# A change to a kernel

A Trainium2 kernel in raw Bass. Each change is traced through the code before it is run; then its result is given, and at the end why.

## The inputs

From the reference program:

~~~python
kernel_name = 'mk_conv_preact_d1_conv_nhwc16_r2_6c1e6b'
_drawn_inputs = setup_inputs
def setup_inputs(seed: int=0):
    np.random.seed(seed)
    _w = jnp.asarray
    def _rec_inputs():
        import jax
        import jax.numpy as jnp
        _gk = jax.random.key(seed)
        x = -0.0002928 + 1 * jax.random.normal(jax.random.fold_in(_gk, 1), (8, 256, 32, 16), jnp.float32)
        return x
    x = _rec_inputs()
    def _L0_conv_setup():
        import jax, jax.numpy as jnp
        import numpy as np
        B, S, C_IN, M = (8, 256, 32, 16)
        C_OUT, N_HEADS = (32, 8)
        C_H = C_OUT * N_HEADS
        def _mv_linear(x, W, b):
            return jnp.einsum('oc,bscm->bsom', W, x) + b[None, None, :, None]
        key = jax.random.key(seed)
        ks = jax.random.split(key, 9)
        scale = 0.02
        return {'x': jax.random.normal(ks[0], (B, S, C_IN, M), dtype=jnp.float32), 'Wq': jax.random.normal(ks[1], (C_H, C_IN), dtype=jnp.float32) * scale, 'bq': jnp.zeros((C_H,), dtype=jnp.float32), 'Wk': jax.random.normal(ks[2], (C_H, C_IN), dtype=jnp.float32) * scale, 'bk': jnp.zeros((C_H,), dtype=jnp.float32), 'Wv': jax.random.normal(ks[3], (C_H, C_IN), dtype=jnp.float32) * scale, 'bv': jnp.zeros((C_H,), dtype=jnp.float32), 'Wo': jax.random.normal(ks[4], (C_OUT, C_H), dtype=jnp.float32) * scale, 'bo': jnp.zeros((C_OUT,), dtype=jnp.float32)}
    _L0_conv_all = _L0_conv_setup()
    _L0_conv_in = {k: v for k, v in _L0_conv_all.items() if k in ('Wq', 'bq', 'Wk', 'bk', 'Wv', 'bv', 'Wo', 'bo')}
    del _L0_conv_all
    return {'x': x, 'L0_conv_Wq': _L0_conv_in['Wq'], 'L0_conv_bq': _L0_conv_in['bq'], 'L0_conv_Wk': _L0_conv_in['Wk'], 'L0_conv_bk': _L0_conv_in['bk'], 'L0_conv_Wv': _L0_conv_in['Wv'], 'L0_conv_bv': _L0_conv_in['bv'], 'L0_conv_Wo': _L0_conv_in['Wo'], 'L0_conv_bo': _L0_conv_in['bo']}
def setup_inputs(seed=0):
    import zlib
    import numpy as np
    out = dict(_drawn_inputs(seed))
    spreads = {'L0_conv_bq': (0.0, 0.388),
     'L0_conv_bk': (0.0, 0.338),
     'L0_conv_bv': (0.0, 0.1),
     'L0_conv_bo': (0.0, 0.1)}
    factors = {'L0_conv_Wq': 8.0, 'L0_conv_Wk': 3.111}
    for name, (base, spread) in spreads.items():
        noise = np.random.default_rng([zlib.crc32(name.encode()), seed]).standard_normal(out[name].shape)
        drawn = base * np.exp(spread * noise) if base else spread * noise
        out[name] = jnp.asarray(drawn.astype(out[name].dtype))
    for name, factor in factors.items():
        out[name] = (out[name] * factor).astype(out[name].dtype)
    return out
~~~

## The kernel

This version passes the check below. Parts that the changes do not touch are left out, as marked.

~~~python
import numpy as np
from contextlib import ExitStack
import concourse.bass as bass
from concourse import mybir
B, S, C, M = 8, 256, 32, 16
CH = 256
G = 8
P = 128
Q = P // C
T = M // Q
SC = S // P
HC = CH // P
PER_GROUP = S * C * (M // G)
EPS = 1e-5
NP = 3
ST = NP * (C + 1)
DIAG = 0
SAME = DIAG + C
MEAN = SAME + P
PICK = MEAN + 2 * P
ONES = PICK + M
LOMASK = ONES + C
OWN = LOMASK + 1
NCONST = OWN + Q
STEADY = dict(
    column_sums=1, gram=1, y01_product=2, a_columns=3, y23_product=4, variance=5, weights=7, sum_rows=7,
    t01_product=9, tb_product=10, mean=10, t23_product=11,
    invert=1, read_gram=2, read_acc=2, sum_diagonal=4, read_a=4, read_variance=6, read_y23=6, sum_groups=8,
    read_weights=9, read_t01=10, read_mean=11, read_tb=11, read_t23=13, high_part=13,
    read_y01=4,
)
FIRST = dict(
    t01_first=3, t23_first=5, tb_first=3, sum_rows_2=2, mean_2=3, column_sums=0, gram=7, variance=10,
    sum_rows=11, mean=12, t01_product=13, tb_product=14, t23_product=15,
    read_t01_first=4, read_t23_first=7, high_first=7, read_tb_first=6, sum_groups_2=2, read_mean_2=4, invert=0,
    read_gram=7, sum_diagonal=8, read_variance=11, sum_groups=12, read_mean=13, read_t01=14, read_tb=15,
    read_t23=15, high_part=15,
)
LAST = dict(
    column_sums=0, a_columns=3, weights=8, y01_product=2, y23_product=6,
    invert=0, read_acc=3, read_a=5, read_weights=11, read_y23=10,
    read_y01=8,
)
def shape_constants():
    p = np.arange(P)
    k = np.zeros((P, NCONST), np.float32)
    k[p, DIAG + p % C] = 1.0
    k[:, SAME:SAME + P] = (p[:, None] // (2 * C) == p[None, :] // (2 * C)) / PER_GROUP
    for hf in range(2):
        rows = (p // C) % 2 == hf
        k[rows, MEAN + hf * P:MEAN + (hf + 1) * P] = -1.0 / (PER_GROUP * C)
    for m in range(M):
        k[C * (m % Q) + m // Q, PICK + m] = 1.0
    k[:, ONES:ONES + C] = 1.0
    k[1:2 * C:2, LOMASK] = -1.0
    k[NP * C + 1, LOMASK] = -1.0
    k[p, OWN + p // C] = 1.0
    return k
def build(nc, x_rows, x_cols, wq_stack, wk_rep, bk_rep, wv, wo, bv, bo_rep, consts, y_cols):
    f32 = mybir.dt.float32
    f32r = mybir.dt.float32r
    ALU = mybir.AluOpType
    ACT = mybir.ActivationFunctionType
    AX = mybir.AxisListType
    NS = 4
    NE = 2 * Q
    LEAD = 1
    AHEAD = 3
    ctx = ExitStack()
    with ctx:
        def sb(name, shape, dt=f32):
            return ctx.enter_context(nc.sbuf_tensor(name, shape, dt))
        def bank(name):
            return ctx.enter_context(nc.psum_tensor(name, [P, 512], f32))
        def sem(name):
            return ctx.enter_context(nc.semaphore(name))
# ... lines 77 to 96 left out
        gram = sb("gram", [P, T, C + 1])
# ... lines 98 to 125 left out
        bx = bank("bx")
        by = bank("by")
        bz = bank("bz")
# ... lines 129 to 154 left out
        t01_mm = sem("t01_mm")
        t23_mm = sem("t23_mm")
        tb_mm = sem("tb_mm")
        t01_done = sem("t01_done")
        t23_done = sem("t23_done")
        tb_done = sem("tb_done")
# ... lines 161 to 171 left out
        a_done = sem("a_done")
# ... lines 173 to 177 left out
        beff_done = sem("beff_done")
        wblk_done = sem("wblk_done")
        y01_mm = sem("y01_mm")
        y23_mm = sem("y23_mm")
        y01_read = sem("y01_read")
        y23_read = sem("y23_read")
        y_stored = sem("y_stored")
        def after(eng, s, count):
            if count > 0:
                eng.wait_ge(s, count)
        def rows_of(eng, j):
            eng.wait_ge(xs_loaded[j], 16)
            return xs[:, j]
        diag_m = k_sb[:, DIAG:DIAG + C]
        same_m = k_sb[:, SAME:SAME + P]
        pick_m = k_sb[:, PICK:PICK + M]
        own_m = k_sb[:, OWN:OWN + Q]
        ones_m = k_sb[:, ONES:ONES + C]
        def slots(first, last):
            return FIRST if first else LAST if last else STEADY
        block = ctx.enter_context(nc.Block())
        @block.sync
        def _(sp):
            def load_rows(j):
                sp.dma_start(xs[:, j], x_rows[j]).then_inc(xs_loaded[j], 16)
            def load_cols(j):
                sp.dma_start(xT[:, j], x_cols[j]).then_inc(xT_loaded[j], 16)
            def stack_up(j, side, first=False):
                after(sp, scores, M * (j - 1))
                sp.wait_ge(hi_done, j + 1)
                def high(q):
                    part = t_parts[C * q:C * q + C, j % 2, 0, None, 0:T, :].to_broadcast([C, 2, T, CH])
                    sp.dma_start(stack[0:2 * C, side, q, :, :].bitcast(f32), part.bitcast(f32)
                                 ).then_inc(stacked[side][q], 16)
                def low(q):
                    sp.dma_start(stack[2 * C:3 * C, side, q, :, :].bitcast(f32),
                                 t_parts[C * q:C * q + C, j % 2, 1, 0:T, :].bitcast(f32)).then_inc(stacked[side][q], 16)
                def bias(part):
                    dst = stack[NP * C:NP * C + 2, side] if part == 0 else stack[NP * C + 2:ST, side]
                    src = t_parts[0:2 * M, j % 2, 0, T, :] if part == 0 else t_parts[0:M, j % 2, 1, T, :]
                    sp.dma_start(dst.bitcast(f32), src.bitcast(f32)).then_inc(bias_stacked[side], 16)
                if first:
                    high(0)
                    bias(0)
                    sp.wait_ge(parts_done, j + 1)
                    low(0)
                    bias(1)
                    for q in range(1, Q):
                        high(q)
                        low(q)
                else:
                    for q in range(Q):
                        high(q)
                    bias(0)
                    sp.wait_ge(parts_done, j + 1)
                    bias(1)
                    for q in range(Q):
                        low(q)
            def store(j):
                sp.wait_ge(y01_read, j + 1)
                sp.wait_ge(y23_read, j + 1)
                sp.dma_start(y_cols[j], yb[:, :, :]).then_inc(y_stored, 16)
            load_rows(0)
            load_rows(1)
            stack_up(0, 0, first=True)
            load_rows(2)
            load_cols(0)
            load_rows(3)
            for b in range(B):
                if b + 1 < B:
                    stack_up(b + 1, (b + 1) % 2)
                    load_cols(b + 1)
                if b + 4 < B:
                    load_rows(b + 4)
                if b >= 2:
                    store(b - 2)
            store(B - 2)
            for h, done in enumerate((y01_read, y23_read)):
                sp.wait_ge(done, B)
                sp.dma_start(y_cols[B - 1, :, 2 * h:2 * h + 2, :], yb_end[:, 2 * h:2 * h + 2, :]
                             ).then_inc(y_stored, 16)
            sp.wait_ge(y_stored, 16 * (B + 1))
        @block.tensor
        def _(pe):
            def sum_rows(j):
                src = rows_of(pe, j)
                after(pe, vare_done, j)
                for ch in range(SC):
                    for hf in range(2):
                        k = 2 * ch + hf
                        mm = nc.tensor.matmul(bx[C * k:C * k + C, 0:CH], ones_m,
                                              src[:, ch, 8 * hf:8 * hf + 8, :].rearrange("p m c -> p (m c)"),
                                              start=True, stop=True)
                mm.then_inc(part_mm, 1)
            def mean(j):
                pe.wait_ge(part_done, j + 1)
                for hf in range(2):
                    mm = nc.tensor.matmul(bx[:, 4 * hf:4 * hf + 4], k_sb[:, MEAN + P * hf:MEAN + P * hf + P],
                                          part[:, :], start=True, stop=True)
                mm.then_inc(mean_mm, 1)
            def gram_of(j):
                pe.wait_ge(mean_done, j + 1)
                pe.wait_ge(centred, j + 1)
                if j == 0:
                    pe.wait_ge(centred_by_dve, 1)
                    pe.wait_ge(set_zeros, 1)
                for t in range(T):
                    for ch in range(SC):
                        for q in range(Q):
                            mm = nc.tensor.matmul(bx[C * q:C * q + C, (C + 1) * t:(C + 1) * (t + 1)],
                                                  xc[:, ch, Q * t + q, 0:C], xc[:, ch, Q * t + q, :],
                                                  start=(ch == 0), stop=(ch == SC - 1))
                mm.then_inc(gram_mm, 1)
            def variance(j):
                pe.wait_ge(gram_done, j + 1)
                pe.wait_ge(trace_done, j + 1)
                nc.tensor.matmul(bx[:, 0:T], same_m, trace[:, :], start=True, stop=True).then_inc(var_mm, 1)
            def t_product(j, first, done, dst=bz):
                pe.wait_ge(gblk_done, j + 1)
                if first == 0:
                    after(pe, t23_done, j)
                    after(pe, y23_read, j - 3)
                elif dst is bz:
                    pe.wait_ge(t01_done, j + 1)
                for i in range(2):
                    mm = nc.tensor.matmul(dst[:, CH * i:CH * i + CH],
                                          gblk[:, first + i].rearrange("p q c -> p (q c)"), wk_sb[:, :],
                                          start=True, stop=True)
                mm.then_inc(done, 1)
            def tb_product(j):
                pe.wait_ge(sblk_done, j + 1)
                after(pe, beff_done, j - 2)
                nc.tensor.matmul(by[0:2 * M, 0:CH], sblk[:, :, :, :].rearrange("p k q t -> p (k q t)"), wk_sb[:, :],
                                 start=True, stop=True).then_inc(tb_mm, 1)
            def score(b, p, side):
                pe.wait_ge(stacked[side][p % Q], 32 * (b // 2 + 1))
                pe.wait_ge(bias_stacked[side], 32 * (b // 2 + 1))
                n = M * b + p
                after(pe, exped, n - NS + 1)
                for h in range(HC):
                    mm = nc.tensor.matmul(s_bank[p % NS][:, CH * h:CH * h + CH], wq_st[:, P * h:P * h + P],
                                          stack[:, side, p % Q, p // Q, :], start=True, stop=True)
                mm.then_inc(scores, 1)
            def column_sums(b, t):
                pe.wait_ge(inverted, T * b + t + 1)
                if t == 0:
                    after(pe, acc_read, b)
                for h in range(HC):
                    for q in range(Q):
                        mm = nc.tensor.matmul(acc[C * q:C * q + C, 0:CH], recip[:, t, q, h, :],
                                              e_sb[:, (Q * t + q) % NE, h, :],
                                              start=(t == 0 and h == 0), stop=(t == T - 1 and h == HC - 1))
                mm.then_inc(summed, 1)
            def a_columns(j):
                pe.wait_ge(acc_read, j + 1)
                pe.wait_ge(tb_done, min(j + 3, B))
                for h in range(HC):
                    mm = nc.tensor.matmul(by[:, M * h:M * h + M], a_sb[:, P * h:P * h + P], pick_m,
                                          start=True, stop=True)
                mm.then_inc(a_mm, 1)
            def weights(j):
                pe.wait_ge(ws_done, j + 1)
                for h in range(HC):
                    for q in range(Q):
                        nc.tensor.matmul(by[C * q:C * q + C, 0:T * C], wv_sb[:, h, :], ws[:, h, :, q, :],
                                         start=(h == 0), stop=(h == HC - 1))
                for h in range(HC):
                    mm = nc.tensor.matmul(by[:, P:P + M], wobv[:, h].rearrange("p q c -> p (q c)"), aT[:, h, :],
                                          start=(h == 0), stop=(h == HC - 1))
                mm.then_inc(w_mm, 1)
            def y_product(j, side, first, done, dst=bz):
                pe.wait_ge(wblk_done, j + 1)
                pe.wait_ge(xcT_done, j + 1)
                if first == 0:
                    pe.wait_ge(t23_done, min(j + 4, B))
                    if j > B - 4:
                        pe.wait_ge(y01_read, j)
                        pe.wait_ge(y23_read, j)
                elif dst is bz:
                    pe.wait_ge(y01_read, j + 1)
                else:
                    pe.wait_ge(y23_read, j)
                for i in range(2):
                    mm = nc.tensor.matmul(dst[:, S * i:S * i + S],
                                          wblk[:, first + i].rearrange("p q c -> p (q c)"),
                                          xcT[:, side, first + i, :], start=True, stop=True)
                mm.then_inc(done, 1)
            def element(b):
                first, last = b == 0, b == B - 1
                at = slots(first, last)
                side = b % 2
                sums, stat, nxt, out, fin = b + 3 < B, b + 2 < B, b + 1 < B, b >= 1, b >= 2
                for p in range(M):
                    if p + AHEAD < M:
                        score(b, p + AHEAD, side)
                    elif nxt:
                        score(b + 1, p + AHEAD - M, 1 - side)
                    if first and p == at["t01_first"]:
                        t_product(1, 0, t01_mm)
                    if first and p == at["sum_rows_2"]:
                        sum_rows(2)
                    if out and p == at["column_sums"]:
                        column_sums(b - 1, T - 1)
                    if first and p == at["t23_first"]:
                        t_product(1, 2, t23_mm)
                    if first and p == at["mean_2"]:
                        mean(2)
                    if first and p == at["tb_first"]:
                        tb_product(1)
                    if stat and p == at["gram"]:
                        gram_of(b + 2)
                    if out and p == at["a_columns"]:
                        a_columns(b - 1)
                    if p % Q == at["column_sums"] and p >= Q:
                        column_sums(b, p // Q - 1)
                    if fin and p == at["y01_product"]:
                        y_product(b - 2, side, 0, y01_mm)
                    if stat and p == at["variance"]:
                        variance(b + 2)
                    if fin and p == at["y23_product"]:
                        y_product(b - 2, side, 2, y23_mm, dst=bx if last else bz)
                    if out and p == at["weights"]:
                        weights(b - 1)
                    if sums and p == at["sum_rows"]:
                        sum_rows(b + 3)
                    if stat and p == at["t01_product"]:
                        t_product(b + 2, 0, t01_mm)
                    if sums and p == at["mean"]:
                        mean(b + 3)
                    if stat and p == at["tb_product"]:
                        tb_product(b + 2)
                    if stat and p == at["t23_product"]:
                        t_product(b + 2, 2, t23_mm)
            pe.wait_ge(k_loaded, 16)
            sum_rows(0)
            mean(0)
            gram_of(0)
            variance(0)
            sum_rows(1)
            pe.wait_ge(w_loaded, 16 * 7)
            t_product(0, 0, t01_mm)
            mean(1)
            tb_product(0)
            t_product(0, 2, t23_mm, dst=s_bank[0])
            gram_of(1)
            variance(1)
            pe.wait_ge(set_dve, 2)
# ... lines 425 to 436 left out
        def _(dve):
            def sum_groups(j):
                dve.wait_ge(part_mm, j + 1)
                nc.vector.tensor_reduce(part[:, :], bx[:, 0:CH].rearrange("p (g e) -> p g e", g=G // 2),
                                        op=ALU.add, axis=AX.X).then_inc(part_done, 1)
            def read_mean(j):
                dve.wait_ge(mean_mm, j + 1)
                after(dve, centred, j)
                nc.vector.tensor_copy(nm[:, :], bx[:, 0:G])
                means = bx[:, 0:G].rearrange("p (t k) -> p t k", k=2)
                for k in range(2):
                    rows = slice(2 * C * k, 2 * C * (k + 1))
                    last = nc.vector.tensor_copy(nmT[rows, bass.ds(j, 1), :], means[rows, None, :, k])
                last.then_inc(mean_done, 1)
            def read_gram(j):
                dve.wait_ge(gram_mm, j + 1)
                after(dve, sblk_done, j)
                nc.vector.tensor_copy(gram[:, :, :].rearrange("p t c -> p (t c)"),
                                      bx[:, 0:T * (C + 1)]).then_inc(gram_done, 1)
            def sum_diagonal(j):
                dve.wait_ge(diag_done, j + 1)
                nc.vector.tensor_reduce(trace[:, :], gdiag[:, :, :], op=ALU.add, axis=AX.X).then_inc(trace_done, 1)
            def read_variance(j):
                dve.wait_ge(var_mm, j + 1)
                nc.vector.tensor_scalar(vare[:, :], bx[:, 0:T], EPS, None, ALU.add).then_inc(vare_done, 1)
                dve.wait_ge(vare_done, j + 1)
                nc.vector.reciprocal(rs2[:, :], vare[:, :]).then_inc(var_done, 1)
            def read_t(j, first, ready, done, src=bz):
                dve.wait_ge(ready, j + 1)
                dve.wait_ge(sblk_done, j + 1)
                after(dve, parts_done, j)
                for i in range(2):
                    last = nc.vector.scalar_tensor_tensor(t_sb[:, first + i, :], bk_sb[:, :],
                                                          ssum[:, first + i:first + i + 1],
                                                          src[:, CH * i:CH * i + CH], ALU.mult, ALU.add)
                last.then_inc(done, 1)
            def read_tb(j):
                dve.wait_ge(tb_mm, j + 1)
                after(dve, parts_done, j)
                nc.vector.scalar_tensor_tensor(t_sb[0:2 * M, T, :], bk_sb[0:2 * M, :], rows_all[0:2 * M, :],
                                               by[0:2 * M, 0:CH], ALU.mult, ALU.add).then_inc(tb_done, 1)
            def high_part(j):
                dve.wait_ge(t23_done, j + 1)
                dve.wait_ge(tb_done, j + 1)
                nc.vector.tensor_copy(t_parts[:, j % 2, 0].rearrange("p t n -> p (t n)"),
                                      t_sb[:, :, :].rearrange("p t n -> p (t n)")).then_inc(hi_done, 1)
            def maximum(b, p):
                dve.wait_ge(scores, M * b + p + 1)
                nc.vector.tensor_reduce(negmax[:, p % NS, :],
                                        s_bank[p % NS][:, :].rearrange("p (h n) -> p h n", h=HC),
                                        op=ALU.max, axis=AX.X, negate=True).then_inc(maxed, 1)
            def invert(b, t):
                dve.wait_ge(exped, M * b + Q * (t + 1))
                nc.vector.reciprocal(recip[:, t, :, :, t], rowsum[:, t % 2, :, :]).then_inc(inverted, 1)
            def read_acc(j):
                dve.wait_ge(summed, T * (j + 1))
                after(dve, a_mm, j)
                nc.vector.tensor_copy(a_sb[:, :], acc[:, 0:CH]).then_inc(acc_read, 1)
            def read_a(j):
                dve.wait_ge(a_mm, j + 1)
                after(dve, w_mm, j)
                nc.vector.tensor_copy(aT[:, :, :].rearrange("p h m -> p (h m)"),
                                      by[:, 0:HC * M]).then_inc(a_done, 1)
            def read_weights(j, last_element=False):
                dve.wait_ge(w_mm, j + 1)
                dve.wait_ge(rs_done, j + 1)
                after(dve, wblk_done, j)
                after(dve, y01_read, j)
                after(dve, y23_read, j)
                nc.vector.tensor_tensor(wn[:, :, :], by[:, 0:T * C].rearrange("p (t c) -> p t c", t=T),
                                        rs[:, bass.ds(j, 1), :].rearrange("p b t -> p (b t)")[:, :, None]
                                        .to_broadcast([P, T, C]), ALU.mult).then_inc(wn_done, 1)
                if not last_element:
                    read_bias(j)
                dve.wait_ge(wn_done, j + 1)
                nc.vector.tensor_tensor(wf[:, :, :], wn[:, :, :], diag_m[:, None, :].to_broadcast([P, T, C]),
                                        ALU.add).then_inc(wf_done, 1)
                if last_element:
                    weight_blocks_last(j)
                    read_bias(j)
            def read_bias(j):
                for q in range(Q):
                    rows = slice(C * q, C * q + C)
                    bias = by[rows, P:P + M].rearrange("p (t q) -> p t q", q=Q)[:, :, q]
                    last = nc.vector.scalar_tensor_tensor(
                        beff[rows, :], bias, bo_sb[rows, :],
                        nmT[rows, bass.ds(j, 1), :].rearrange("p b t -> p (b t)"), ALU.add, ALU.subtract)
                last.then_inc(beff_done, 1)
            def read_y23(j, src=bz, dst=yb):
                dve.wait_ge(y23_mm, j + 1)
                dve.wait_ge(beff_done, j + 1)
                if dst is yb:
                    dve.wait_ge(y01_read, j + 1)
                nc.vector.tensor_tensor(dst[:, 2:4, :], src[:, :].rearrange("p (i s) -> p i s", i=2),
                                        beff[:, 2:4, None].to_broadcast([P, 2, S]), ALU.add).then_inc(y23_read, 1)
            def element(b):
                first, last = b == 0, b == B - 1
                at = slots(first, last)
                sums, stat, nxt, out, fin = b + 3 < B, b + 2 < B, b + 1 < B, b >= 1, b >= 2
                for p in range(M):
                    if p + LEAD < M:
                        maximum(b, p + LEAD)
                    elif nxt:
                        maximum(b + 1, p + LEAD - M)
                    if out and p == at["invert"]:
                        invert(b - 1, T - 1)
                    if p % Q == at["invert"] and p >= Q:
                        invert(b, p // Q - 1)
                    if first and p == at["read_t01_first"]:
                        read_t(1, 0, t01_mm, t01_done)
                    if first and p == at["sum_groups_2"]:
                        sum_groups(2)
                    if stat and p == at["read_gram"]:
                        read_gram(b + 2)
                    if out and p == at["read_acc"]:
                        read_acc(b - 1)
                    if first and p == at["read_tb_first"]:
                        read_tb(1)
                    if first and p == at["read_t23_first"]:
                        read_t(1, 2, t23_mm, t23_done)
                    if first and p == at["read_mean_2"]:
                        read_mean(2)
                    if first and p == at["high_first"]:
                        high_part(1)
                    if out and p == at["read_a"]:
                        read_a(b - 1)
                    if stat and p == at["sum_diagonal"]:
                        sum_diagonal(b + 2)
                    if stat and p == at["read_variance"]:
                        read_variance(b + 2)
                    if fin and p == at["read_y23"]:
                        read_y23(b - 2, src=bx if last else bz)
                    if sums and p == at["sum_groups"]:
                        sum_groups(b + 3)
                    if out and p == at["read_weights"]:
                        read_weights(b - 1)
                    if stat and p == at["read_t01"]:
                        read_t(b + 2, 0, t01_mm, t01_done)
                    if sums and p == at["read_mean"]:
                        read_mean(b + 3)
                    if stat and p == at["read_tb"]:
                        read_tb(b + 2)
                    if stat and p == at["read_t23"]:
                        read_t(b + 2, 2, t23_mm, t23_done)
                    if stat and p == at["high_part"]:
                        high_part(b + 2)
            def centre_first():
                dve.wait_ge(mean_done, 1)
                shift = nm[:, :, None, None].to_broadcast([P, G, M // G, C])
                nc.vector.tensor_tensor(xc[:, 0, :, 0:C].rearrange("p (g k) c -> p g k c", g=G),
                                        xs[:, 0, 0].rearrange("p (g k) c -> p g k c", g=G), shift, ALU.add
                                        ).then_inc(centred_by_dve, 1)
            def split_wq():
                dve.wait_ge(w_loaded, 16 * 7)
                nc.vector.tensor_copy(wq_hi[:, :], wq_raw[:, :]).then_inc(set_dve, 1)
                dve.wait_ge(set_dve, 1)
                nc.vector.scalar_tensor_tensor(wq_st[:, :], wq_hi[:, :].bitcast(f32),
                                               k_sb[0:ST, LOMASK:LOMASK + 1], wq_raw[:, :], ALU.mult, ALU.add
                                               ).then_inc(set_dve, 1)
            def diagonal_first():
                dve.wait_ge(gram_mm, 1)
                nc.vector.tensor_tensor(gdiag[:, :, :], bx[:, 0:T * (C + 1)].rearrange("p (t c) -> p t c", t=T)[:, :, 0:C],
                                        diag_m[:, None, :].to_broadcast([P, T, C]), ALU.mult
                                        ).then_inc(diag_done, 1)
            def blocks_first():
                dve.wait_ge(var_done, 1)
                nc.vector.tensor_tensor(gnorm[:, :, :], gram[:, :, 0:C], rs2[:, :, None].to_broadcast([P, T, C]),
                                        ALU.mult).then_inc(gnorm_done, 1)
                dve.wait_ge(gnorm_done, 1)
                nc.vector.tensor_tensor(gblk[:, :, :, :], gnorm[:, :, None, :].to_broadcast([P, T, Q, C]),
                                        own_m[:, None, :, None].to_broadcast([P, T, Q, C]), ALU.mult
                                        ).then_inc(gblk_done, 1)
            def low_part_first():
                dve.wait_ge(hi_done, 1)
                nc.vector.tensor_tensor(t_parts[:, 0, 1], t_sb[:, :, :], t_parts[:, 0, 0].bitcast(f32), ALU.subtract
                                        ).then_inc(parts_done, 1)
# ... lines 613 to 637 left out
            def scale_wo_last(j):
                dve.wait_ge(a_done, j + 1)
                dve.wait_ge(w_mm, j)
                nc.vector.tensor_tensor(ws[:, :, :, :, :].rearrange("p h t q c -> p h (t q) c"),
                                        wo_sb[:, :, None, :].to_broadcast([P, HC, M, C]),
                                        aT[:, :, :, None].to_broadcast([P, HC, M, C]), ALU.mult
                                        ).then_inc(ws_done, 1)
            def weight_blocks_last(j):
                dve.wait_ge(wf_done, j + 1)
                dve.wait_ge(y23_mm, j)
                nc.vector.tensor_tensor(wblk[:, :, :, :], wf[:, :, None, :].to_broadcast([P, T, Q, C]),
                                        own_m[:, None, :, None].to_broadcast([P, T, Q, C]), ALU.mult
                                        ).then_inc(wblk_done, 1)
# ... lines 651 to 658 left out
        def _(act):
            def exponentials(b, p):
                n = M * b + p
                act.wait_ge(maxed, n + 1)
                if p % Q == 0:
                    after(act, summed, T * b + p // Q - 1)
                for h in range(HC):
                    last = nc.scalar.activation(e_sb[:, p % NE, h, :], s_bank[p % NS][:, CH * h:CH * h + CH],
                                                ACT.Exp, bias=negmax[:, p % NS, h:h + 1],
                                                accum_out=rowsum[:, p // Q % 2, p % Q, h:h + 1])
                last.then_inc(exped, 1)
            def read_y01(j, dst=yb):
                act.wait_ge(y01_mm, j + 1)
                act.wait_ge(beff_done, j + 1)
                if dst is yb:
                    after(act, y_stored, 16 * j)
                for i in range(2):
                    last = nc.scalar.activation(dst[:, i, :], bz[:, S * i:S * i + S], ACT.Identity,
                                                bias=beff[:, i:i + 1])
                last.then_inc(y01_read, 1)
            def element(b):
                at = slots(b == 0, b == B - 1)
                for p in range(M):
                    exponentials(b, p)
                    if b >= 2 and p == at["read_y01"]:
                        read_y01(b - 2)
            act.dma_start(k_sb[:, :], consts).then_inc(k_loaded, 16)
            for dst, src in ((wk_sb, wk_rep), (wq_raw, wq_stack), (bk_sb, bk_rep),
                             (bv_sb, bv), (bo_sb, bo_rep)):
                act.dma_start(dst[:, :], src).then_inc(w_loaded, 16)
            for dst, src in ((wo_sb, wo), (wv_sb, wv)):
                act.dma_start(dst[:, :, :], src.rearrange("(h p) c -> p h c", p=P)).then_inc(w_loaded, 16)
            nc.scalar.preload_act_table(ACT.Exp)
            for b in range(B):
                element(b)
            read_y01(B - 2)
            read_y01(B - 1, dst=yb_end)
        @block.gpsimd
        def _(pool):
            def centre_rows(j, chunks=range(SC)):
                pool.wait_ge(mean_done, j + 1)
                src = rows_of(pool, j)
                after(pool, gram_mm, j)
                for ch in chunks:
                    shift = nm[:, :, None, None].to_broadcast([P, G, M // G, C])
                    last = nc.gpsimd.tensor_tensor(
                        xc[:, ch, :, 0:C].rearrange("p (g k) c -> p g k c", g=G),
                        src[:, ch, :, :].rearrange("p (g k) c -> p g k c", g=G), shift, ALU.add)
                last.then_inc(centred, 1)
            def diagonal(j):
                pool.wait_ge(gram_done, j + 1)
                after(pool, trace_done, j)
                nc.gpsimd.tensor_tensor(gdiag[:, :, :], gram[:, :, 0:C],
                                        diag_m[:, None, :].to_broadcast([P, T, C]), ALU.mult
                                        ).then_inc(diag_done, 1)
            def gram_blocks(j):
                pool.wait_ge(var_done, j + 1)
                nc.gpsimd.tensor_tensor(gnorm[:, :, :], gram[:, :, 0:C],
                                        rs2[:, :, None].to_broadcast([P, T, C]), ALU.mult).then_inc(gnorm_done, 1)
                pool.wait_ge(gnorm_done, j + 1)
                after(pool, t23_mm, j)
                nc.gpsimd.tensor_tensor(gblk[:, :, :, :], gnorm[:, :, None, :].to_broadcast([P, T, Q, C]),
                                        own_m[:, None, :, None].to_broadcast([P, T, Q, C]), ALU.mult
                                        ).then_inc(gblk_done, 1)
            def sum_blocks(j):
                pool.wait_ge(var_done, j + 1)
                nc.gpsimd.tensor_tensor(rs_now[:, :], vare[:, :], half[:, :], ALU.pow).then_inc(std_done, 1)
                pool.wait_ge(std_done, j + 1)
                after(pool, tb_mm, j)
                after(pool, t23_done, j)
                nc.gpsimd.tensor_tensor(ssum[:, :], gram[:, :, C], rs_now[:, :], ALU.mult).then_inc(ssum_done, 1)
                nc.gpsimd.tensor_copy(rs[:, bass.ds(j, 1), :], rs_now[:, None, :]).then_inc(rs_done, 1)
                pool.wait_ge(ssum_done, j + 1)
                nc.gpsimd.tensor_tensor(sblk[:, :, :, :], ssum[:, None, None, :].to_broadcast([P, 2, Q, T]),
                                        own_m[:, None, :, None].to_broadcast([P, 2, Q, T]), ALU.mult
                                        ).then_inc(sblk_done, 1)
            def low_part(j):
                pool.wait_ge(hi_done, j + 1)
                nc.gpsimd.tensor_tensor(t_parts[:, j % 2, 1], t_sb[:, :, :], t_parts[:, j % 2, 0].bitcast(f32), ALU.subtract
                                        ).then_inc(parts_done, 1)
            def centre_cols(j, side):
                pool.wait_ge(xT_loaded[j], 16)
                pool.wait_ge(mean_done, j + 1)
                after(pool, y23_mm, j - 1)
                shift = nmT[:, bass.ds(j, 1), :].rearrange("p b t -> p (b t)")[:, :, None].to_broadcast([P, T, S])
                nc.gpsimd.tensor_tensor(xcT[:, side, :, :], xT[:, j], shift, ALU.add).then_inc(xcT_done, 1)
            def scale_wo(j):
                pool.wait_ge(a_done, j + 1)
                after(pool, w_mm, j)
                nc.gpsimd.tensor_tensor(ws[:, :, :, :, :].rearrange("p h t q c -> p h (t q) c"),
                                        wo_sb[:, :, None, :].to_broadcast([P, HC, M, C]),
                                        aT[:, :, :, None].to_broadcast([P, HC, M, C]), ALU.mult
                                        ).then_inc(ws_done, 1)
            def weight_blocks(j):
                pool.wait_ge(wf_done, j + 1)
                nc.gpsimd.tensor_tensor(wblk[:, :, :, :], wf[:, :, None, :].to_broadcast([P, T, Q, C]),
                                        own_m[:, None, :, None].to_broadcast([P, T, Q, C]), ALU.mult
                                        ).then_inc(wblk_done, 1)
# ... lines 757 to 763 left out
            for h in range(HC):
                last = nc.gpsimd.tensor_scalar(wobv[:, h], wo_sb[:, h, None, :].to_broadcast([P, Q, C]),
                                               bv_sb[:, h:h + 1], 0.0, ALU.mult, ALU.add)
            last.then_inc(set_pool, 1)
            sum_blocks(0)
            centre_rows(1)
            diagonal(1)
            def element(b):
                if b == 0:
                    gram_blocks(1)
                    sum_blocks(1)
                    centre_rows(2)
                    low_part(1)
                if b + 2 < B:
                    diagonal(b + 2)
                if b >= 1:
                    scale_wo(b - 1)
                if b + 2 < B:
                    gram_blocks(b + 2)
                    sum_blocks(b + 2)
                if b >= 1 and b + 1 < B:
                    weight_blocks(b - 1)
                if b + 3 < B:
                    centre_rows(b + 3)
                if b + 2 < B:
                    low_part(b + 2)
                centre_cols(b, b % 2)
            for b in range(B):
                element(b)
            weight_blocks(B - 2)
def kernel(x, L0_conv_Wq, L0_conv_bq, L0_conv_Wk, L0_conv_bk, L0_conv_Wv, L0_conv_bv, L0_conv_Wo, L0_conv_bo):
    import concourse.bacc as bacc
    from concourse.bass_utils import run_bass_kernel_spmd
    x, wq, bq, wk, bk, wv, bv, wo, bo = (np.asarray(a) for a in (
        x, L0_conv_Wq, L0_conv_bq, L0_conv_Wk, L0_conv_bk, L0_conv_Wv, L0_conv_bv, L0_conv_Wo, L0_conv_bo))
    arrays = {
# ... lines 800 to 807 left out
        "bo_rep": np.tile(bo, Q)[:, None],
# ... lines 809 to 812 left out
    args = [nc.dram_tensor(name, a.shape, mybir.dt.from_np(a.dtype), kind="ExternalInput").ap()
            for name, a in arrays.items()]
    y = nc.dram_tensor("y_cols", (B, P, T, S), mybir.dt.float32, kind="ExternalOutput").ap()
# ... lines 816 to 819 left out
~~~

## The check

Each version is built for the chip and then run in the instruction-level simulator with its race detector on. The run must end, and the outputs must be finite and agree with the reference within bounds. A version can fail by a data race, a semaphore race, a deadlock, NaN or inf, wrong values, a read of memory that it has not written, or a refusal by the build. The simulator fills memory that was never written with NaN and refuses most reads of bytes that still belong to an earlier tile. The race detector takes semaphore waits and drains, with what follows from them, as order. Queue order serves between TensorE's matmuls and transposes, except in the row-tile case below; on another engine it does not order a compute instruction's write after an earlier compute instruction's read, whatever the distance. It also counts as data races, when nothing orders them, two engines on one PSUM bank and 32-partition quadrant, reads included; two matmuls from different row tiles of one tiling mode into one bank and quadrant; and two Pool instructions in which different Q7 cores both read or both write the same 16 partitions, the cores being counted from each operand's start partition. A wait on an engine's compute instruction covers its earlier compute instructions. Most reads of SBUF or PSUM bytes last written under another tensor's name are refused, padding included.

## Change 1, to the kernel above

~~~diff
--- before.py
+++ after.py
@@ -22,25 +22,33 @@
 LOMASK = ONES + C
 OWN = LOMASK + 1
 NCONST = OWN + Q
-STEADY = dict(
-    column_sums=1, gram=1, y01_product=2, a_columns=3, y23_product=4, variance=5, weights=7, sum_rows=7,
-    t01_product=9, tb_product=10, mean=10, t23_product=11,
-    invert=1, read_gram=2, read_acc=2, sum_diagonal=4, read_a=4, read_variance=6, read_y23=6, sum_groups=8,
-    read_weights=9, read_t01=10, read_mean=11, read_tb=11, read_t23=13, high_part=13,
-    read_y01=4,
+ANCHOR = {1: 2, 2: 15, 3: 28, **{j: M * (j - 2) + 10 for j in range(4, B)}}
+CHAIN = dict(
+    sum_rows=-19, mean=-16, gram=-12, variance=-8, t01_product=0, tb_product=1, t23_product=2,
+    sum_groups=-18, read_mean=-14, read_gram=-10, sum_diagonal=-9, read_variance=-6, read_t01=2, read_tb=3,
+    read_t23=4, high_part=5,
 )
-FIRST = dict(
-    t01_first=3, t23_first=5, tb_first=3, sum_rows_2=2, mean_2=3, column_sums=0, gram=7, variance=10,
-    sum_rows=11, mean=12, t01_product=13, tb_product=14, t23_product=15,
-    read_t01_first=4, read_t23_first=7, high_first=7, read_tb_first=6, sum_groups_2=2, read_mean_2=4, invert=0,
-    read_gram=7, sum_diagonal=8, read_variance=11, sum_groups=12, read_mean=13, read_t01=14, read_tb=15,
-    read_t23=15, high_part=15,
-)
-LAST = dict(
-    column_sums=0, a_columns=3, weights=8, y01_product=2, y23_product=6,
-    invert=0, read_acc=3, read_a=5, read_weights=11, read_y23=10,
-    read_y01=8,
-)
+CHAIN_2 = {**CHAIN, **dict(
+    sum_rows=-13, mean=-11, gram=-8, variance=-4,
+    sum_groups=-13, read_mean=-11, read_gram=-8, sum_diagonal=-6, read_variance=-3,
+)}
+CHAIN_3 = {**CHAIN, **dict(
+    sum_rows=-15, mean=-13, gram=-10, variance=-7,
+    sum_groups=-14, read_mean=-12, read_gram=-9, sum_diagonal=-8, read_variance=-6,
+)}
+STATISTICS = ("sum_rows", "mean", "gram", "variance", "sum_groups", "read_mean", "read_gram", "sum_diagonal",
+              "read_variance")
+OUT = dict(column_sums=1, invert=1, read_acc=3, a_columns=5, read_a=7, weights=15,
+           read_weights=1, y01_product=6, y23_product=8, read_y01=8, read_y23=10)
+OUT_LAST = dict(column_sums=0, invert=0, read_acc=3, a_columns=4, read_a=6, weights=10,
+                read_weights=1, y01_product=5, y23_product=8, read_y01=8, read_y23=10, read_weights_last=12)
+def due(step, slot):
+    for j, anchor in ANCHOR.items():
+        if j == 1 and step in STATISTICS:
+            continue
+        if slot == anchor + {2: CHAIN_2, 3: CHAIN_3}.get(j, CHAIN)[step]:
+            return j
+    return None
 def shape_constants():
     p = np.arange(P)
     k = np.zeros((P, NCONST), np.float32)
@@ -193,8 +201,8 @@
         pick_m = k_sb[:, PICK:PICK + M]
         own_m = k_sb[:, OWN:OWN + Q]
         ones_m = k_sb[:, ONES:ONES + C]
-        def slots(first, last):
-            return FIRST if first else LAST if last else STEADY
+        def slots(last):
+            return OUT_LAST if last else OUT
         block = ctx.enter_context(nc.Block())
         @block.sync
         def _(sp):
@@ -306,7 +314,7 @@
                 mm.then_inc(done, 1)
             def tb_product(j):
                 pe.wait_ge(sblk_done, j + 1)
-                after(pe, beff_done, j - 2)
+                after(pe, a_done, j - 2)
                 nc.tensor.matmul(by[0:2 * M, 0:CH], sblk[:, :, :, :].rearrange("p k q t -> p (k q t)"), wk_sb[:, :],
                                  start=True, stop=True).then_inc(tb_mm, 1)
             def score(b, p, side):
@@ -331,12 +339,14 @@
             def a_columns(j):
                 pe.wait_ge(acc_read, j + 1)
                 pe.wait_ge(tb_done, min(j + 3, B))
+                after(pe, beff_done, j)
                 for h in range(HC):
                     mm = nc.tensor.matmul(by[:, M * h:M * h + M], a_sb[:, P * h:P * h + P], pick_m,
                                           start=True, stop=True)
                 mm.then_inc(a_mm, 1)
             def weights(j):
                 pe.wait_ge(ws_done, j + 1)
+                pe.wait_ge(tb_done, min(j + 4, B))
                 for h in range(HC):
                     for q in range(Q):
                         nc.tensor.matmul(by[C * q:C * q + C, 0:T * C], wv_sb[:, h, :], ws[:, h, :, q, :],
@@ -363,51 +373,40 @@
                                           xcT[:, side, first + i, :], start=True, stop=True)
                 mm.then_inc(done, 1)
             def element(b):
-                first, last = b == 0, b == B - 1
-                at = slots(first, last)
+                at = slots(b == B - 1)
                 side = b % 2
-                sums, stat, nxt, out, fin = b + 3 < B, b + 2 < B, b + 1 < B, b >= 1, b >= 2
                 for p in range(M):
+                    slot = M * b + p
                     if p + AHEAD < M:
                         score(b, p + AHEAD, side)
-                    elif nxt:
+                    elif b + 1 < B:
                         score(b + 1, p + AHEAD - M, 1 - side)
-                    if first and p == at["t01_first"]:
-                        t_product(1, 0, t01_mm)
-                    if first and p == at["sum_rows_2"]:
-                        sum_rows(2)
-                    if out and p == at["column_sums"]:
+                    if b >= 1 and p == at["column_sums"]:
                         column_sums(b - 1, T - 1)
-                    if first and p == at["t23_first"]:
-                        t_product(1, 2, t23_mm)
-                    if first and p == at["mean_2"]:
-                        mean(2)
-                    if first and p == at["tb_first"]:
-                        tb_product(1)
-                    if stat and p == at["gram"]:
-                        gram_of(b + 2)
-                    if out and p == at["a_columns"]:
-                        a_columns(b - 1)
                     if p % Q == at["column_sums"] and p >= Q:
                         column_sums(b, p // Q - 1)
-                    if fin and p == at["y01_product"]:
+                    if (j := due("variance", slot)) is not None:
+                        variance(j)
+                    if (j := due("sum_rows", slot)) is not None:
+                        sum_rows(j)
+                    if b >= 1 and p == at["a_columns"]:
+                        a_columns(b - 1)
+                    if b >= 2 and p == at["y01_product"]:
                         y_product(b - 2, side, 0, y01_mm)
-                    if stat and p == at["variance"]:
-                        variance(b + 2)
-                    if fin and p == at["y23_product"]:
-                        y_product(b - 2, side, 2, y23_mm, dst=bx if last else bz)
-                    if out and p == at["weights"]:
+                    if (j := due("mean", slot)) is not None:
+                        mean(j)
+                    if b >= 2 and p == at["y23_product"]:
+                        y_product(b - 2, side, 2, y23_mm, dst=bx if b == B - 1 else bz)
+                    if (j := due("t01_product", slot)) is not None:
+                        t_product(j, 0, t01_mm)
+                    if (j := due("tb_product", slot)) is not None:
+                        tb_product(j)
+                    if (j := due("t23_product", slot)) is not None:
+                        t_product(j, 2, t23_mm)
+                    if (j := due("gram", slot)) is not None:
+                        gram_of(j)
+                    if b >= 1 and p == at["weights"]:
                         weights(b - 1)
-                    if sums and p == at["sum_rows"]:
-                        sum_rows(b + 3)
-                    if stat and p == at["t01_product"]:
-                        t_product(b + 2, 0, t01_mm)
-                    if sums and p == at["mean"]:
-                        mean(b + 3)
-                    if stat and p == at["tb_product"]:
-                        tb_product(b + 2)
-                    if stat and p == at["t23_product"]:
-                        t_product(b + 2, 2, t23_mm)
             pe.wait_ge(k_loaded, 16)
             sum_rows(0)
             mean(0)
@@ -530,56 +529,46 @@
                 nc.vector.tensor_tensor(dst[:, 2:4, :], src[:, :].rearrange("p (i s) -> p i s", i=2),
                                         beff[:, 2:4, None].to_broadcast([P, 2, S]), ALU.add).then_inc(y23_read, 1)
             def element(b):
-                first, last = b == 0, b == B - 1
-                at = slots(first, last)
-                sums, stat, nxt, out, fin = b + 3 < B, b + 2 < B, b + 1 < B, b >= 1, b >= 2
+                last = b == B - 1
+                at = slots(last)
                 for p in range(M):
+                    slot = M * b + p
                     if p + LEAD < M:
                         maximum(b, p + LEAD)
-                    elif nxt:
+                    elif b + 1 < B:
                         maximum(b + 1, p + LEAD - M)
-                    if out and p == at["invert"]:
+                    if b >= 1 and p == at["invert"]:
                         invert(b - 1, T - 1)
                     if p % Q == at["invert"] and p >= Q:
                         invert(b, p // Q - 1)
-                    if first and p == at["read_t01_first"]:
-                        read_t(1, 0, t01_mm, t01_done)
-                    if first and p == at["sum_groups_2"]:
-                        sum_groups(2)
-                    if stat and p == at["read_gram"]:
-                        read_gram(b + 2)
-                    if out and p == at["read_acc"]:
+                    if (j := due("read_gram", slot)) is not None:
+                        read_gram(j)
+                    if (j := due("sum_diagonal", slot)) is not None:
+                        sum_diagonal(j)
+                    if b >= 2 and p == at["read_weights"]:
+                        read_weights(b - 2)
+                    if b >= 1 and p == at["read_acc"]:
                         read_acc(b - 1)
-                    if first and p == at["read_tb_first"]:
-                        read_tb(1)
-                    if first and p == at["read_t23_first"]:
-                        read_t(1, 2, t23_mm, t23_done)
-                    if first and p == at["read_mean_2"]:
-                        read_mean(2)
-                    if first and p == at["high_first"]:
-                        high_part(1)
-                    if out and p == at["read_a"]:
+                    if (j := due("read_variance", slot)) is not None:
+                        read_variance(j)
+                    if (j := due("sum_groups", slot)) is not None:
+                        sum_groups(j)
+                    if b >= 1 and p == at["read_a"]:
                         read_a(b - 1)
-                    if stat and p == at["sum_diagonal"]:
-                        sum_diagonal(b + 2)
-                    if stat and p == at["read_variance"]:
-                        read_variance(b + 2)
-                    if fin and p == at["read_y23"]:
+                    if b >= 2 and p == at["read_y23"]:
                         read_y23(b - 2, src=bx if last else bz)
-                    if sums and p == at["sum_groups"]:
-                        sum_groups(b + 3)
-                    if out and p == at["read_weights"]:
+                    if (j := due("read_mean", slot)) is not None:
+                        read_mean(j)
+                    if last and p == at["read_weights_last"]:
                         read_weights(b - 1)
-                    if stat and p == at["read_t01"]:
-                        read_t(b + 2, 0, t01_mm, t01_done)
-                    if sums and p == at["read_mean"]:
-                        read_mean(b + 3)
-                    if stat and p == at["read_tb"]:
-                        read_tb(b + 2)
-                    if stat and p == at["read_t23"]:
-                        read_t(b + 2, 2, t23_mm, t23_done)
-                    if stat and p == at["high_part"]:
-                        high_part(b + 2)
+                    if (j := due("read_t01", slot)) is not None:
+                        read_t(j, 0, t01_mm, t01_done)
+                    if (j := due("read_tb", slot)) is not None:
+                        read_tb(j)
+                    if (j := due("read_t23", slot)) is not None:
+                        read_t(j, 2, t23_mm, t23_done)
+                    if (j := due("high_part", slot)) is not None:
+                        high_part(j)
             def centre_first():
                 dve.wait_ge(mean_done, 1)
                 shift = nm[:, :, None, None].to_broadcast([P, G, M // G, C])
@@ -677,7 +666,7 @@
                                                 bias=beff[:, i:i + 1])
                 last.then_inc(y01_read, 1)
             def element(b):
-                at = slots(b == 0, b == B - 1)
+                at = slots(b == B - 1)
                 for p in range(M):
                     exponentials(b, p)
                     if b >= 2 and p == at["read_y01"]:
@@ -774,20 +763,23 @@
                     sum_blocks(1)
                     centre_rows(2)
                     low_part(1)
-                if b + 2 < B:
-                    diagonal(b + 2)
-                if b >= 1:
+                    diagonal(2)
+                    gram_blocks(2)
+                    sum_blocks(2)
+                else:
+                    if b + 2 < B:
+                        diagonal(b + 2)
+                    if b + 1 < B:
+                        low_part(b + 1)
+                    if b >= 2:
+                        weight_blocks(b - 2)
+                    if b + 2 < B:
+                        gram_blocks(b + 2)
+                        sum_blocks(b + 2)
                     scale_wo(b - 1)
-                if b + 2 < B:
-                    gram_blocks(b + 2)
-                    sum_blocks(b + 2)
-                if b >= 1 and b + 1 < B:
-                    weight_blocks(b - 1)
+                centre_cols(b, b % 2)
                 if b + 3 < B:
                     centre_rows(b + 3)
-                if b + 2 < B:
-                    low_part(b + 2)
-                centre_cols(b, b % 2)
             for b in range(B):
                 element(b)
             weight_blocks(B - 2)
~~~

### Trace

1. Hunks in order.
- Constants: `STEADY/FIRST/LAST` give way to `ANCHOR`, `CHAIN`, `CHAIN_2`, `CHAIN_3`, `OUT`, `OUT_LAST` and `due`, keyed by the global slot 16b+p.
- `slots` takes `last` only.
- `tb_product`: the wait on `beff_done` becomes `a_done`, j-2 (bank `by`).
- `a_columns` gains `after(pe, beff_done, j)`; `weights` gains `tb_done >= min(j+4, B)`.
- PE `element`: new call order on `bx`, `by`, `bz`.
- DVE `element`: likewise; `read_weights(b-2)` is now at p=1.
- ACT: the `slots` call.
- Pool `element`: `diagonal/gram_blocks/sum_blocks(2)` move into b=0, `low_part` runs for b+1, `weight_blocks` for b-2, and `centre_cols` comes before `centre_rows`.

2. Is every step issued exactly once? Anchors are j=1:2, 2:15, 3:28, 4:42, 5:58, 6:74, 7:90.
PE sum_rows/mean/gram/variance: j=2 at 2,4,7,11; j=3 at 13,15,18,21; j=4 at 23,26,30,34; j=5 at 39,42,46,50; j=7 at 71,74,78,82.
t01/tb/t23: 2,3,4; 15,16,17; 28,29,30; 42,43,44; ... 90,91,92.
For one step no two j share a slot, and no slot is negative. Statistics for j=1 are skipped, and the prologue has them (`gram_of(1)`, `variance(1)`). Every key read exists; `read_weights_last` is guarded by `last`.

3. Bank `bx`. Does `sum_rows(j)` overwrite a variance still being read? `after(pe, vare_done, j)` covers `read_variance(j-1)`: DVE slots 12, 22, 36 precede PE slots 13, 23, 39. `mean` waits `part_done`, `gram_of` waits `mean_done`, `variance` waits `gram_done`. In the last element `y_product(5, ..., dst=bx)` follows `t23_done >= 8` from the y01 half, later on DVE than `read_variance(7)`. Ordered.

4. Bank `by`, where waits changed. In element b: a_columns(b-1) p=5, read_a p=7, tb(b+2) p=11, read_tb p=13, weights(b-1) p=15, read_weights(b-1) at p=1 of b+1.
- tb(4), slot 43: waits `a_done >= 2`, that is read_a(1) at DVE slot 39. read_weights(0), bias included, sits at slot 33 earlier on DVE, so the same wait covers it.
- tb(3), slot 29: `a_done >= 1`, read_a(0) at 23.
- tb(2), slot 16: the count is 0, so who orders it after read_tb(1)? PE slot 15, `t_product(2,0)`, waits `t23_done >= 2`; read_t23(1) is DVE slot 6 and read_tb(1) slot 5. Covered.
- tb(1): score(0) already waited for the stack, whose DMA follows `hi_done`, after `tb_done` 1.
- a_columns(1), slot 37: `beff_done >= 1` (slot 33), `tb_done >= 4` (slot 31). a_columns(0), slot 21: `tb_done >= 3`, slot 18.
- weights(0), slot 31: `tb_done >= 4`, slot 31; `ws_done` implies read_a(0). weights(4), slot 95: `tb_done >= 8`, slot 93.
No pair on `by` is left open.

5. Bank `bz`. t01(4), slot 42, follows y_product(0) at 38 and 40; it waits `y23_read >= 1`, DVE slot 42, and `read_y23` itself waits `y01_read`. y_product(0), slot 38, waits `t23_done >= 4`, slot 32. y_product(1), slot 54, comes after t01(4), which had `y23_read >= 1`, and waits `t23_done >= 5`. For j=5 the explicit `y01_read`/`y23_read` waits apply. The bank stays single-user.

6. Can PE and DVE wait on each other? DVE slot s needs score s+1, issued at PE slot s-2. PE slot 31 (weights 0) waits DVE slot 31, which needs the score from PE 29 and tb(3) from 29. DVE slot 33 runs sum_diagonal(4), read_weights(0) (w_mm 1, PE 31), then high_part(3). PE 34 needs DVE 33, which needs PE 31. At slot 4, DVE has read_mean(2) before read_t01(1); PE has mean(2) before t23(1), and t23(1) is the one waiting for `t01_done`. At slot 7, gram(2) precedes read_gram(2), then high_part(1); Pool's centre_rows(2) stands before low_part(1). No cycle there.

7. Pool order, b=0: gram_blocks(1), sum_blocks(1), centre_rows(2), low_part(1), diagonal(2) (DVE 7), gram_blocks(2) (DVE 12), sum_blocks(2) (`tb_mm` 2, `t23_done` 2), centre_cols(0), centre_rows(3) (read_mean 16). gram(3) at PE 18 needs the last: satisfied.
b=1: diagonal(3) at 19, low_part(2) at 20, gram_blocks(3) at 22, sum_blocks(3), scale_wo(0) at 23, centre_cols(1), centre_rows(4) at 28; gram(4) is PE 30.
b=2: diagonal(4) at 32, low_part(3) and weight_blocks(0) at 33, gram_blocks(4) at 36, scale_wo(1) at 39, centre_cols(2) after y_product(0) at PE 40, centre_rows(5) at 44; gram(5) is PE 46. y_product(0) needs weight_blocks(0), which is earlier on Pool.
b=7: weight_blocks(5), scale_wo(6), centre_cols(7) after y_product(5) at p=8. No stall without end.

8. Do the moved Pool steps overwrite live data? `gram`: read_gram(j) waits `sblk_done >= j`, which also covers the Pool reads of `gram`, `vare` and `rs2`. `gnorm`, `ssum`, `rs_now`: on Pool, `diagonal(j)` waits `gram_done` j+1, itself behind `sblk_done` j, so same-engine write-after-read has a semaphore path, sum_blocks(1) to (2) included. `gblk` waits `t23_mm`; `sblk` waits `tb_mm`; `ssum` waits `t23_done`. `nm`: read_mean(j) waits `centred >= j`, so centre_rows(3) at the end of Pool b=0 precedes read_mean(4) at 28.

9. Is the later `low_part` in time? score(2,0) is PE 29, with low_part(2) near 20; score(3,0) is PE 45, with low_part(3) near 33; score(7,0) is PE 109, with high_part(7) at 95 and low_part(7) in Pool b=6. `t_parts[j%2]` could still be read by the DMA of j-2: high_part(3), slot 33, comes after maxima waiting `scores >= 34`, which rest on `stacked`; high_part(2), slot 20, is past all of element 0. `t_sb` is held by `after(dve, parts_done, j)`: read_t(4) at 44 waits low_part(3).

10. Delayed `read_weights(b-2)`. `wblk` and `beff` still have one copy. It waits `wblk_done`, `y01_read` and `y23_read` >= b-2; those reads occurred in element b-1 at p=8 and 10. In the last element read_weights(5) is p=1, y23(5) is read at p=10, read_weights(6) at p=12 waits both counts at 6. `rs` and `nmT` are indexed by j, so age does no harm. `aT`: read_a waits `w_mm`, PE slot 15 of the element before. weight_blocks(6) follows `wf_done` 7, hence both y reads of 5.

11. Row-sum path: element 0 now uses column_sums=1, giving p=5, 9, 13 and (0,3) at slot 17. Exponentials at p=4k wait for (b,k-2), issued at p=4k-3. In element 7 the slots are 0, 4, 8, 12 and `invert` keeps pace. read_acc at p=3 precedes column_sums(b,0), which waits `acc_read` anyway.

12. SP: stack_up(b+1) needs low_part(b+1) from Pool b; store(b-2) follows it and the y reads of element b. ACT's read_y01(b-2) waits store(b-3), issued an iteration earlier. The PE and DVE tails are left out; a_columns(7) with `beff_done >= 7` is met by read_weights(6) at p=12 of the DVE loop.

13. Weighing: no unordered pair, cycle or stale value was found. The riskiest new access is tb_product(j) writing `by` after the weaker-looking `after(pe, a_done, j - 2)`; DVE order (read_weights p=1, read_a p=7) closes it, with `tb_done >= min(j+4, B)` in `weights` as the partner. What remains is the unseen tails. The forecast is a pass.

Verdict before the run: it passes the check (chance of passing: 87 in 100).

### Result

The version passed the check. It also gave the right result on a Trainium2 chip.

## Why change 1 passed

A near version deadlocked:

~~~text
DeadlockException: Deadlock detected!
simulate(): machine quiescent with 47 timeline(s) still parked — deadlock:
  core 0 I-1916: parked on SemWait { wait: SyncWait { sync_type: semaphore, id: 129, ant_name: Some("diag_done"), wait_mode: sem_ge_imm, wait_value: Some(3), wait_reg: None }, receive_overhead_ns: 7 }
  core 0 I-2617: parked on SemWait { wait: SyncWait { sync_type: semaphore, id: 159, ant_name: Some("maxed"), wait_mode: sem_ge_imm, wait_value: Some(11), wait_reg: None }, receive_overhead_ns: 8 }
[cut]
~~~

From that version to this one:

~~~diff
--- before.py
+++ after.py
@@ -23,17 +23,17 @@
 OWN = LOMASK + 1
 NCONST = OWN + Q
-ANCHOR = {1: 3, 2: 15, **{j: M * (j - 2) + 10 for j in range(3, B)}}
+ANCHOR = {1: 2, 2: 15, 3: 28, **{j: M * (j - 2) + 10 for j in range(4, B)}}
 CHAIN = dict(
-    sum_rows=-20, mean=-17, gram=-12, variance=-8, t01_product=0, tb_product=1, t23_product=2,
-    sum_groups=-19, read_mean=-15, read_gram=-10, sum_diagonal=-9, read_variance=-6, read_t01=2, read_tb=3,
+    sum_rows=-19, mean=-16, gram=-12, variance=-8, t01_product=0, tb_product=1, t23_product=2,
+    sum_groups=-18, read_mean=-14, read_gram=-10, sum_diagonal=-9, read_variance=-6, read_t01=2, read_tb=3,
     read_t23=4, high_part=5,
 )
 CHAIN_2 = {**CHAIN, **dict(
-    sum_rows=-13, mean=-11, gram=-8, variance=-5,
-    sum_groups=-13, read_mean=-11, read_gram=-8, sum_diagonal=-7, read_variance=-5,
+    sum_rows=-13, mean=-11, gram=-8, variance=-4,
+    sum_groups=-13, read_mean=-11, read_gram=-8, sum_diagonal=-6, read_variance=-3,
 )}
 CHAIN_3 = {**CHAIN, **dict(
     sum_rows=-15, mean=-13, gram=-10, variance=-7,
-    sum_groups=-15, read_mean=-13, read_gram=-9, sum_diagonal=-8, read_variance=-6,
+    sum_groups=-14, read_mean=-12, read_gram=-9, sum_diagonal=-8, read_variance=-6,
 )}
 STATISTICS = ("sum_rows", "mean", "gram", "variance", "sum_groups", "read_mean", "read_gram", "sum_diagonal",
~~~

The tight spot is a two-way order between DVE and Pool in element 0. Pool issues `low_part(1)` and only then `diagonal(2)`. `low_part(1)` waits `hi_done` 2, which `high_part(1)` on DVE gives, and `sum_diagonal(2)` on DVE waits `diag_done` 3, which `diagonal(2)` gives. So DVE must issue `high_part(1)` before `sum_diagonal(2)`.

Here `ANCHOR` 1 is 2 and `high_part=5`, slot 7. `CHAIN_2` has `sum_diagonal=-6` from 15, slot 9. The order holds. The kernel before the change had the same Pool order, protected by `high_first=7` and `sum_diagonal=8`.

The near version has anchor 3, so `high_part(1)` is due at slot 8, and `sum_diagonal=-7` also gives slot 8. Within a DVE slot the body tests `sum_diagonal` near the top and `high_part` last. DVE parks on `diag_done` 3 and Pool on `hi_done` 2. The message shows the first wait (I-1916). I-2617, on `maxed` 11, fits exponential 10 behind a DVE that issued maxima 0 to 9, the last at slot 8; the prologue maximum is left out, and the Pool wait is in the cut part, so both are likely. The deciding rule comes from the code: each engine's waits hold back its later instructions.

The trace in hindsight. The forecast was right. It rested on steps 6 and 7, which walk the cross-engine waits. They come near the decisive pair: step 6 has "then high_part(1); Pool's centre_rows(2) stands before low_part(1)" and step 7 lists `low_part(1)` ahead of `diagonal(2)`. Neither sets `high_part(1)` at DVE slot 7 against `sum_diagonal(2)` at slot 9, so the narrow margin is never named, and step 13 calls `tb_product` on `by` the riskiest access instead. Its order there does hold. The pass settles the doubt about the unseen tails, on which step 12 leaned, for the simulator, and the right result on the chip agrees.

To carry over. When per-step slots in an interleaved schedule are moved, list for each other engine the order of its blocking waits and check that the moved engine issues the producer matching each of them before it reaches a wait of its own that only that other engine's later instructions meet, also within one slot, where the order of the `if` tests decides.
